# A change to a kernel

A Trainium2 kernel in raw Bass. Each change is traced through the code before it is run; then its result is given, and at the end why.

## The inputs

From the reference program:

~~~python
kernel_name = 'mk_hybrid_d2_jaxref_r8_187ce4'
~~~

The reference program's inputs, by name, type and shape:

~~~text
L0_attn_a_X: float32 [4, 512, 128]
L0_attn_a_Wq: float32 [128, 1024]
L0_attn_a_Wk: float32 [128, 256]
L0_attn_a_Wv: float32 [128, 256]
L0_attn_a_Wpost: float32 [1024, 128]
L0_attn_b_Wq: float32 [128, 256]
L0_attn_b_Wk: float32 [128, 256]
L0_attn_b_Wv: float32 [128, 128]
L0_attn_b_Wo: float32 [128, 128]
L0_attn_b_lambda_q1: float32 [8]
L0_attn_b_lambda_k1: float32 [8]
L0_attn_b_lambda_q2: float32 [8]
L0_attn_b_lambda_k2: float32 [8]
L0_attn_b_gamma: float32 [128]
L0_attn_b_beta: float32 [128]
L0_ffn_W_r: float32 [128, 128]
L0_ffn_W_k: float32 [128, 128]
L0_ffn_W_v: float32 [128, 128]
L0_ffn_mu_r: float32 [128]
L0_ffn_mu_k: float32 [128]
L1_attn_a_cpe1_w: float32 [128, 1, 3]
L1_attn_a_cpe1_b: float32 [128]
L1_attn_a_norm1_g: float32 [128]
L1_attn_a_norm1_b: float32 [128]
L1_attn_a_in_w: float32 [128, 128]
L1_attn_a_in_b: float32 [128]
L1_attn_a_actp_w: float32 [128, 128]
L1_attn_a_actp_b: float32 [128]
L1_attn_a_dwc_w: float32 [128, 1, 3]
L1_attn_a_dwc_b: float32 [128]
L1_attn_a_qk_w: float32 [128, 256]
L1_attn_a_qk_b: float32 [256]
L1_attn_a_lepe_w: float32 [128, 1, 3]
L1_attn_a_lepe_b: float32 [128]
L1_attn_a_out_w: float32 [128, 128]
L1_attn_a_out_b: float32 [128]
L1_attn_a_cpe2_w: float32 [128, 1, 3]
L1_attn_a_cpe2_b: float32 [128]
L1_attn_a_norm2_g: float32 [128]
L1_attn_a_norm2_b: float32 [128]
L1_attn_a_fc1_w: float32 [128, 512]
L1_attn_a_fc1_b: float32 [512]
L1_attn_a_fc2_w: float32 [512, 128]
L1_attn_a_fc2_b: float32 [128]
L1_attn_b_wq_w: float32 [128, 128]
L1_attn_b_wq_b: float32 [128]
L1_attn_b_wk_w: float32 [128, 128]
L1_attn_b_wk_b: float32 [128]
L1_attn_b_wv_w: float32 [128, 128]
L1_attn_b_wv_b: float32 [128]
L1_attn_b_wo_w: float32 [128, 128]
L1_attn_b_wo_b: float32 [128]
L1_ffn_w_router: float32 [128, 8]
L1_ffn_w_gating: float32 [128, 8]
L1_ffn_w_gate: float32 [8, 128, 512]
L1_ffn_w_up: float32 [8, 128, 512]
L1_ffn_w_down: float32 [8, 512, 128]
~~~

## The kernel

This version passes the check below. Parts that the changes do not touch are left out, as marked.

~~~python
from contextlib import ExitStack
import numpy as np
import concourse.bass as bass
from concourse import mybir
P = 128
C = 128
B = 4
T = 512
N = B * T
NT = N // P
TPC = T // P
HH = 4
D8 = 8
DA = 64
NE = 8
FF = 512
FB = FF // P
UNITS = HH * TPC
LEAD_A = 3
LEAD_N = 8
SPLIT8 = 3
ROWS8 = SPLIT8 * SPLIT8 * D8
SHIFT8 = 96
NSH = 2 * HH
EPS = 1e-5
F32 = mybir.dt.float32
BF16 = mybir.dt.bfloat16
ALU = mybir.AluOpType
ACT = mybir.ActivationFunctionType
AX = mybir.AxisListType
W_COLS = [
    ("a_wq", 1024), ("a_wk", 256), ("a_wv", 256), ("a_wpost", 1024),
    ("b_wq", 256), ("b_wk", 256), ("b_wv", 128), ("b_wo", 1024),
    ("c_wq", 128), ("c_wk", 128), ("c_wv", 128), ("c_wo", 512), ("c_vb", 128),
    ("f_wr", 128), ("f_wk", 128), ("f_wv", 128),
    ("m_in", 128), ("m_actp", 128), ("m_qk", 256), ("m_out", 128), ("m_fc1", 512), ("m_fc2", 512),
    ("e_route", 16), ("lam", 4 * D8),
]
K_COLS = [("ident", 128), ("mean", 128), ("rope", 128), ("ropeT", 128), ("block", 128), ("pick", 6)]
V_COLS = [
    "f_mur", "f_muk", "c_qb", "c_kb", "c_ob", "b_gamma", "b_beta",
    "cpe1_w0", "cpe1_w1", "cpe1_w2", "cpe1_b", "n1_g", "n1_b", "in_b", "actp_b",
    "dwc_w0", "dwc_w1", "dwc_w2", "dwc_b", "q_b", "k_b", "lepe_w0", "lepe_w1", "lepe_w2", "lepe_b",
    "out_b", "cpe2_w0", "cpe2_w1", "cpe2_w2", "cpe2_b", "n2_g", "n2_b",
    "fc1_b0", "fc1_b1", "fc1_b2", "fc1_b3", "fc2_b", "odd", "zero", "eps", "tiny",
]
LAMBDA_INIT = 0.8 - 0.6 * float(np.exp(-0.3 * 11))
def offsets(cols):
    at, out = 0, {}
    for name, n in cols:
        out[name] = (at, n)
        at += n
    return out, at
def few(g, n):
    return isinstance(g, int) and g < n
def run_groups(eng, ng, body, head=2, tail=2):
    loops = (ng - head - tail) // 3
    for g in range(head):
        body(g, g % 3, g // 3)
    with eng.Fori(0, loops) as t:
        for q in range(head, head + 3):
            body(3 * t + q, q % 3, t + q // 3)
    for g in range(3 * loops + head, ng):
        body(g, g % 3, g // 3)
def build(nc, x_in, wts, cst, vec, moe_w, stack_const, ident_bf, out):
    wofs, wn = offsets(W_COLS)
    kofs, kn = offsets(K_COLS)
    with ExitStack() as ctx:
        def sb(name, shape, dt=F32):
            return ctx.enter_context(nc.sbuf_tensor(name, shape, dt))
        sems = {}
        def sem(name):
            if name not in sems:
                sems[name] = ctx.enter_context(nc.semaphore(name))
            return sems[name]
        def dram(name, shape, dt):
            return nc.dram_tensor(name, shape, dt, kind="Internal").ap()
# ... lines 78 to 98 left out
        osum = sq[:, 0:2 * T].rearrange("p (s t) -> p s t", s=2)
        osum3 = sq[:, 0:3 * T].rearrange("p (s t) -> p s t", s=3)
        n_inv = std[:, 2 * T:3 * T]
        onorm = std[:, 0:2 * T].rearrange("p (s t) -> p s t", s=2)
        maskrow = sq[:, N // 2:N].bitcast(BF16)
        mx = sb("mx", [P, UNITS])
# ... lines 105 to 109 left out
        ps = ctx.enter_context(nc.psum_tensor("ps", [P, 8, T], F32))
        def w(name, a=0, n=None):
            o, full = wofs[name]
            return wsb[:, o + a:o + a + (full - a if n is None else n)]
        def k(name):
            o, n = kofs[name]
            return ksb[:, o:o + n]
        def v(name):
            i = V_COLS.index(name)
            return vsb[:, i:i + 1]
        def ch(t, c):
            return t[:, c * T:(c + 1) * T]
        def bf_view(at, n):
            return arena[:, at:at + n // 2].bitcast(BF16)
# ... lines 124 to 148 left out
        def link(dve, ins):
            dchain[0] += 1
            ins.then_inc(sem("dve_chain"), 1)
            dve.wait_ge(sem("dve_chain"), dchain[0])
        def stage_end(eng, s):
            eng.drain().then_inc(sem("stage_done"), 1)
            eng.wait_ge(sem("stage_done"), 5 * s)
# ... lines 156 to 173 left out
        def ln_act(act, i, dst):
            for c in range(B):
                act.wait_ge(sem("ln_cent"), B * i + c + 1)
                nc.scalar.activation(ch(sq, c), ch(dst, c), ACT.Square).then_inc(sem("ln_sq"), 1)
            for c in range(B):
                act.wait_ge(sem("ln_var"), B * i + c + 1)
                nc.scalar.activation(dev[:, TPC * c:TPC * (c + 1)], bankB[c][:, 0:TPC], ACT.Sqrt, bias=v("eps")) \
                    .then_inc(sem("ln_std"), 1)
# ... lines 182 to 196 left out
        def conv_dve(dve, dst, src, c, center, left, right, bias):
            d, s = ch(dst, c), ch(src, c)
            link(dve, nc.vector.tensor_scalar(d, s, v(center), v(bias), ALU.mult, ALU.add))
            link(dve, nc.vector.scalar_tensor_tensor(d[:, 1:T], s[:, 0:T - 1], v(left), d[:, 1:T], ALU.mult, ALU.add))
            return nc.vector.scalar_tensor_tensor(d[:, 0:T - 1], s[:, 1:T], v(right), d[:, 0:T - 1],
                                                  ALU.mult, ALU.add)
        x_tok = sq[:, :].rearrange("p (t c) -> p t c", t=NT)
        def load_sp(sp):
            sp.dma_start(x_tok, x_in.rearrange("b (t p) c -> p (b t) c", p=P)).then_inc(sem("x_loaded"), 16)
            sp.dma_start(ksb[:, :], cst).then_inc(sem("const_loaded"), 16)
            sp.dma_start(vsb[:, :], vec).then_inc(sem("const_loaded"), 16)
            sp.dma_start(identb[:, :], ident_bf).then_inc(sem("const_loaded"), 16)
            sp.dma_start(wsb[:, :], wts).then_inc(sem("weights_loaded"), 16)
            sp.dma_start(moe[:, :, :, :], moe_w).then_inc(sem("moe_loaded"), 16)
            sp.wait_ge(sem("x_loaded"), 16)
            sp.wait_ge(sem("const_loaded"), 48)
        def load_pe(pe):
            pe.wait_ge(sem("x_loaded"), 16)
            pe.wait_ge(sem("const_loaded"), 48)
            for t in range(NT):
                nc.tensor.transpose(ps[:, t // TPC, (t % TPC) * P:(t % TPC + 1) * P], x_tok[:, t, :],
                                    k("ident")).then_inc(sem("x_turned"), 1)
        def load_act(act):
            for c in range(B):
                act.wait_ge(sem("x_turned"), TPC * (c + 1))
                nc.scalar.activation(ch(x, c), bankA[c], ACT.Copy).then_inc(sem("x_set"), 1)
        NQA, NKA = 8, 2
        NPA = NQA + NKA
        def aproj_pe(pe):
            ln_pe(pe, 0, x)
            pe.wait_ge(sem("weights_loaded"), 16)
            for b in range(B):
                pe.wait_ge(sem("ln_out"), b + 1)
                for j in range(NPA):
# ... lines 231 to 233 left out
                    if n >= 8:
                        pe.wait_ge(sem("a_lo"), n - 7)
                    lhs = w("a_wq", j * P, P) if j < NQA else w("a_wk", (j - NQA) * P, P)
                    nc.tensor.matmul(ps[:, n % 8, :], lhs, ch(xn, b), start=True, stop=True).then_inc(sem("a_proj"), 1)
            for t in range(NT):
                n = NPA * B + t
                if t < 8:
                    pe.wait_ge(sem("a_lo"), n - 7)
                else:
                    pe.wait_ge(sem("a_vset"), t - 7)
                nc.tensor.matmul(ps[:, n % 8, 0:HH * DA], xn[:, t * P:(t + 1) * P], w("a_wv"), start=True,
                                 stop=True).then_inc(sem("a_vproj"), 1)
        def aproj_act(act):
            ln_act(act, 0, xn)
            for n in range(NPA * B):
                act.wait_ge(sem("a_proj"), n + 1)
                if n >= 4:
                    act.wait_ge(sem(f"a_put{n % 4}"), 16 * (n // 4))
                    act.wait_ge(sem("a_lo"), n - 3)
                nc.scalar.activation(parts_out[:, n % 4, 0, :], ps[:, n % 8, :], ACT.Copy).then_inc(sem("a_hi"), 1)
            for t in range(NT):
                act.wait_ge(sem("a_vproj"), t + 1)
                nc.scalar.activation(v_wide[:, t, :], ps[:, (NPA * B + t) % 8, 0:HH * DA],
                                     ACT.Copy).then_inc(sem("a_vset"), 1)
        def aproj_dve(dve):
            ln_dve(dve, 0, x, xn)
            for n in range(NPA * B):
                dve.wait_ge(sem("a_hi"), n + 1)
                if n >= 4:
                    dve.wait_ge(sem(f"pool_put{n % 4}"), 16 * (n // 4))
                nc.vector.tensor_tensor(parts_out[:, n % 4, 1, :], ps[:, n % 8, :], parts_out[:, n % 4, 0, :],
                                        ALU.subtract).then_inc(sem("a_lo"), 1)
        def a_store(eng, part, ready, put):
            for n in range(NPA * B):
                b, j = n // NPA, n % NPA
                eng.wait_ge(sem(ready), n + 1)
                if j < NQA:
                    dst = a_q[HH * b + j // 2, part, :, 2 * (j % 2):2 * (j % 2) + 2, :].rearrange("d h t -> h d t")
                else:
                    g = HH * b + 2 * (j - NQA)
                    dst = a_k[g:g + 2, part, :, :]
                eng.dma_start(dst, parts_out[:, n % 4, part, :]).then_inc(sem(f"{put}{n % 4}"), 16)
        def aproj_sp(sp):
            a_store(sp, 0, "a_hi", "a_put")
            for t in range(NT):
                sp.wait_ge(sem("a_vset"), t + 1)
                b, i = t // TPC, t % TPC
                sp.dma_start(a_v[HH * b:HH * b + HH, :, i, :].rearrange("g p d -> p g d"),
                             v_wide[:, t, :].rearrange("p (g d) -> p g d", g=HH)).then_inc(sem("a_vput"), 16)
            for i in range(4):
                sp.wait_ge(sem(f"a_put{i}"), 16 * NPA * B // 4)
            sp.wait_ge(sem("a_vput"), 16 * NT)
        def aproj_pool(pool):
            for c in range(B):
                pool.wait_ge(sem("ln_out"), c + 1)
                nc.gpsimd.tensor_tensor(ch(x, c), ch(x, c), ch(xn, c), ALU.add).then_inc(sem("x_plus_n"), 1)
            a_store(pool, 1, "a_lo", "pool_put")
            for i in range(4):
                pool.wait_ge(sem(f"pool_put{i}"), 16 * NPA * B // 4)
        NGA = 16
        def aload(sp, g, m):
            s = sem(f"a_got{m}")
            sp.dma_start(st_a[m], a_q[bass.ds(g, 1), 0].rearrange("g d h t -> g d (h t)").broadcast_to([2, DA, HH * T])).then_inc(s, 16)
            sp.dma_start(st_b[m][0:DA], a_q[bass.ds(g, 1), 1].rearrange("g d h t -> (g d) h t")).then_inc(s, 16)
            sp.dma_start(ka[m], a_k[bass.ds(g, 1)].rearrange("g a d t -> (g a d) t")).then_inc(s, 16)
            sp.dma_start(st_c[m][0:DA], a_k[bass.ds(g, 1), 0].rearrange("g d t -> d g t")
                         .broadcast_to([DA, HH, T])).then_inc(s, 16)
            sp.dma_start(va[m][:, :, DA:2 * DA], a_v[bass.ds(g, 1)].rearrange("g p k d -> (g p) k d")).then_inc(s, 16)
        def a_sp(sp):
# ... lines 303 to 306 left out
            aload(sp, 1, 1)
            def body(g, m, o):
                if isinstance(g, int) and g + 2 >= NGA:
                    return
                if not (isinstance(g, int) and g == 0):
                    sp.wait_ge(sem("a_av"), UNITS * g)
                aload(sp, g + 2, (m + 2) % 3)
            run_groups(sp, NGA, body)
            sp.wait_ge(sem("a_sel"), 48)
        def a_pe(pe):
            def pass1(m, u, slot):
                h, i = u // TPC, u % TPC
                q = slice(i * P, (i + 1) * P)
                nc.tensor.matmul(score[slot], st_a[m][:, h, q], ka[m], start=True, stop=False)
                nc.tensor.matmul(score[slot], st_b[m][0:DA, h, q], st_c[m][0:DA, h, :], start=False,
                                 stop=True).then_inc(sem("a_s"), 1)
            def values(g, m, u, first):
                h, i = u // TPC, u % TPC
                pe.wait_ge(sem("a_exp"), UNITS * g + u + 1)
                if i == 0 and not (first and h < 2):
                    pe.wait_ge(sem("a_oset"), HH * g + h - 1)
                o = DA if h % 2 == 0 else 0
                nc.tensor.matmul(o_bank[h % 2], va[m][:, i, o:o + P], pbuf[:, u % 4, :], start=(i == 0),
                                 stop=(i == TPC - 1)).then_inc(sem("a_av"), 1)
            def turn_sums(g, pair):
                pe.wait_ge(sem("a_oset"), HH * g + 2 * pair + 2)
                for i in range(TPC):
                    for j in range(2):
                        last = nc.tensor.matmul(sh_bank[:, 2 * i + j:2 * i + j + 1], osum[:, j, i * P:(i + 1) * P],
                                                k("pick")[:, HH + j:HH + j + 1], start=True, stop=True)
                last.then_inc(sem("a_sums"), 1)
            def spread(g, pair):
                pe.wait_ge(sem("a_rec"), 2 * g + pair + 1)
                for i in range(TPC):
                    for j in range(2):
                        last = nc.tensor.matmul(sh_bank[DA * j:DA * j + DA, i * P:(i + 1) * P],
                                                rsum[:, 2 * i + j:2 * i + j + 1].broadcast_to([P, DA]), k("ident"),
                                                start=True, stop=True)
                last.then_inc(sem("a_spread"), 1)
            def project(g, m, pair, first):
                if pair == 0:
                    pe.wait_ge(sem("a_wset"), g + 1)
                    if not first:
                        pe.wait_ge(sem("a_add"), g)
                pe.wait_ge(sem("a_norm"), HH * g + 2 * pair + 2)
                nc.tensor.matmul(pr_bank, wog[:, m, pair * P:(pair + 1) * P], onorm[:, pair, :],
                                 start=(pair == 0), stop=(pair == 1)).then_inc(sem("a_pr"), 1)
            def turn_shift(g):
                pe.wait_ge(sem("a_shift"), g + 1)
                for i in range(TPC):
                    last = nc.tensor.matmul(sh_bank[0:NSH, i * P:(i + 1) * P], shift[:, i, :, :], identb[:, :],
                                            start=True, stop=True)
                last.then_inc(sem("a_turn"), 1)
            pe.wait_ge(sem("a_got0"), 80)
            for u in range(UNITS + LEAD_A):
# ... lines 362 to 366 left out
                pass1(u // UNITS, u % UNITS, u % 2)
            def body(g, m, o):
                first = isinstance(g, int) and g == 0
                if first:
                    pe.wait_ge(sem("a_sel"), 48)
                    pe.wait_ge(sem("a_ones"), 1)
                for u in range(UNITS):
                    h, i = u // TPC, u % TPC
                    ahead, u1 = 1 + (u + LEAD_A) // UNITS, (u + LEAD_A) % UNITS
                    if not (isinstance(g, int) and g + ahead >= NGA):
                        if u1 == 0:
                            pe.wait_ge(sem(f"a_got{(m + 2) % 3}"), 80 * (o + (m + 2) // 3 + 1))
                        pe.wait_ge(sem("a_max"), UNITS * (g + ahead) + u1 - 1)
                        pass1((m + ahead) % 3, u1, u1 % 2)
                    if i == 0:
                        pe.wait_ge(sem("a_shset"), HH * g + h + 1)
                    if not (first and u < 2):
                        pe.wait_ge(sem("a_exp"), UNITS * g + u - 1)
                    q = slice(i * P, (i + 1) * P)
                    nc.tensor.matmul(tscore[u % 2], ka[m][:, q], st_a[m][:, h, :], start=True, stop=False)
                    nc.tensor.matmul(tscore[u % 2], st_c[m][0:DA + NSH, h, q], st_b[m][0:DA + NSH, h, :],
                                     start=False, stop=True).then_inc(sem("a_t"), 1)
                    if u >= 1:
                        values(g, m, u - 1, first)
                    elif not first:
                        values(g - 1, (m + 2) % 3, UNITS - 1, False)
                    if not first and u == 3:
                        pe.wait_ge(sem("a_shset"), HH * g + HH)
                        turn_sums(g - 1, 1)
                    if not first and u == 5:
                        spread(g - 1, 1)
                    if not first and u == 7:
                        project(g - 1, (m + 2) % 3, 1, first)
                    if u == 11:
                        if first:
                            pe.wait_ge(sem("a_shset"), HH)
                        turn_sums(g, 0)
                    if u == 13:
                        spread(g, 0)
                    if u == 15:
                        project(g, m, 0, first)
                        if not (isinstance(g, int) and g == NGA - 1):
                            turn_shift(g + 1)
# ... lines 410 to 414 left out
        def a_act(act):
            def shifts(g, m):
                act.wait_ge(sem("a_turn"), g + 1)
                for h in range(HH):
                    nc.scalar.activation(st_b[m][DA:DA + NSH, h, :], sh_bank[0:NSH, :], ACT.Copy) \
                        .then_inc(sem("a_shset"), 1)
            shifts(0, 0)
            def copy_out(g, h, first):
                act.wait_ge(sem("a_av"), UNITS * g + TPC * h + TPC)
                if not (first and h < 2):
                    act.wait_ge(sem("a_norm"), HH * g + h - 1)
                nc.scalar.activation(osum[:, h % 2, :], o_bank[h % 2], ACT.Copy).then_inc(sem("a_oset"), 1)
            def body(g, m, o):
                first = isinstance(g, int) and g == 0
                for u in range(UNITS):
                    act.wait_ge(sem("a_t"), UNITS * g + u + 1)
                    if not (first and u < 4):
                        act.wait_ge(sem("a_av"), UNITS * g + u - 3)
                    nc.scalar.activation(pbuf[:, u % 4, :], tscore[u % 2], ACT.Exp, scale=DA ** -0.5) \
                        .then_inc(sem("a_exp"), 1)
                    if u == 1 and not first:
                        copy_out(g - 1, 3, False)
                    if u == 7:
                        copy_out(g, 0, first)
                    if u == 9:
                        copy_out(g, 1, first)
                    if u == 14:
                        copy_out(g, 2, first)
                if not (isinstance(g, int) and g == NGA - 1):
                    shifts(g + 1, (m + 1) % 3)
            run_groups(act, NGA, body)
            copy_out(NGA - 1, 3, False)
        def a_dve(dve):
            def row_max(n, u):
                dve.wait_ge(sem("a_s"), n)
                h, i = u // TPC, u % TPC
                nc.vector.reduce_max(mx[:, i * HH + h:i * HH + h + 1], score[u % 2], AX.X).then_inc(sem("a_max"), 1)
            def negate(n, g):
                dve.wait_ge(sem("a_max"), n)
                m3 = mx[:, :].rearrange("p (i h) -> p i h", i=TPC)
                nc.vector.tensor_scalar(shift[:, :, 0, :], m3, -1.0, None, ALU.mult).then_inc(sem("a_shift_hi"), 1)
                dve.wait_ge(sem("a_shift_hi"), g + 1)
                nc.vector.scalar_tensor_tensor(shift[:, :, 1, :], m3, -1.0, shift[:, :, 0, :], ALU.mult,
                                               ALU.subtract).then_inc(sem("a_shift"), 1)
                dve.wait_ge(sem("a_shift"), g + 1)
            def add(g):
                dve.wait_ge(sem("a_pr"), 2 * g + 2)
                at = (g // HH) * T
                nc.vector.tensor_tensor(x[:, bass.ds(at, T)], x[:, bass.ds(at, T)], pr_bank, ALU.add) \
                    .then_inc(sem("a_add"), 1)
            def recip(g, pair):
                dve.wait_ge(sem("a_sums"), 2 * g + pair + 1)
                nc.vector.reciprocal(rsum[:, 0:2 * TPC], sh_bank[:, 0:2 * TPC]).then_inc(sem("a_rec"), 1)
            def norm(g, pair, first):
                dve.wait_ge(sem("a_spread"), 2 * g + pair + 1)
                if not first:
                    dve.wait_ge(sem("a_pr"), 2 * g + pair - 1)
                for j in range(2):
                    r = slice(DA * j, DA * j + DA)
                    nc.vector.tensor_tensor(onorm[r, pair, :], osum[r, j, :], sh_bank[r, :], ALU.mult) \
                        .then_inc(sem("a_norm"), 1)
            for u in range(UNITS + LEAD_A):
                if u == UNITS:
                    negate(UNITS, 0)
                row_max(u + 1, u % UNITS)
            def body(g, m, o):
                first = isinstance(g, int) and g == 0
                for u in range(UNITS):
                    ahead, u1 = 1 + (u + LEAD_A) // UNITS, (u + LEAD_A) % UNITS
                    if not (isinstance(g, int) and g + ahead >= NGA):
                        row_max(UNITS * (g + ahead) + u1 + 1, u1)
                        if u1 == UNITS - 1:
                            negate(UNITS * (g + 2), g + 1)
                    if not first and u == 4:
                        recip(g - 1, 1)
                    if not first and u == 6:
                        norm(g - 1, 1, isinstance(g, int) and g == 1)
                    if not first and u == 8:
                        add(g - 1)
                    if u == 12:
                        recip(g, 0)
                    if u == 14:
                        norm(g, 0, first)
            run_groups(dve, NGA, body)
            recip(NGA - 1, 1)
            norm(NGA - 1, 1, False)
            add(NGA - 1)
        def a_pool(pool):
            for m in range(3):
                nc.gpsimd.memset(va[m][:, :, 0:DA], 1.0)
                last = nc.gpsimd.memset(va[m][:, :, 2 * DA:3 * DA], 1.0)
            last.then_inc(sem("a_ones"), 1)
            def body(g, m, o):
                if not (isinstance(g, int) and g < 3):
                    pool.wait_ge(sem("a_pr"), 2 * g - 4)
                kv = g % HH
                nc.gpsimd.tensor_copy(wog[:, m, :], wsb[:, bass.ds(kv * (2 * P) + wofs["a_wpost"][0], 2 * P)]) \
                    .then_inc(sem("a_wset"), 1)
            run_groups(pool, NGA, body, 3, 0)
        class Narrow:
            def __init__(self, n, ln, tensors, groups_per_batch, heads, bias, masked, before):
                self.n, self.ln, self.tensors, self.gpb = n, ln, tensors, groups_per_batch
                self.heads, self.bias, self.masked = heads, bias, masked
                self.ng = B * groups_per_batch
                self.before = before
                self.pool_base = 4 * NPA * B if before is None else before.pool_base + 4 * before.np
                self.np = 2 * tensors * B
            def s(self, name):
                return sem(f"n_{name}")
            def base(self, name):
                if self.before is None:
                    return 0
                e = self.before
                if name[:3] == "got":
                    return 96 * len(range(int(name[3]), e.ng, 3))
                if name[:3] == "put":
                    return 32 * (e.np // 4)
                once = {"mask": 1, "maskput": 16, "rows": 96, "ones": 1, "vproj": NT, "vset": NT}
                if name in once:
                    return once[name]
                if name in ("proj", "full", "rest", "mid", "hi", "lo"):
                    return e.np
                return e.ng * {"s": UNITS, "max": UNITS, "t": UNITS, "exp": UNITS, "shset": HH, "av": TPC,
                               "gath": 16, "recput": 16, "recgot": 16}.get(name, 1)
            def proj(self, idx):
                b, j = idx // (2 * self.tensors), idx % (2 * self.tensors)
                kind, tj = ("q", j) if j < self.tensors else ("k", j - self.tensors)
                return b, kind, tj
            def proj_pe(self, pe):
# ... lines 544 to 560 left out
                def middle(idx):
                    act.wait_ge(self.s("rest"), self.base("rest") + idx + 1)
                    nc.scalar.activation(parts_out[:, idx % 4, 1, :], ch(pb[1], idx % 4), ACT.Copy) \
                        .then_inc(self.s("mid"), 1)
# ... lines 565 to 574 left out
            def proj_dve(self, dve):
# ... lines 576 to 586 left out
                for t in range(NT):
                    dve.wait_ge(self.s("vproj"), self.base("vproj") + t + 1)
                    src = ps[:, 6 + t % 2, 0:C]
                    if self.n == "c":
                        nc.vector.tensor_tensor(v_narrow[:, t, :], src, w("c_vb"), ALU.add).then_inc(self.s("vset"), 1)
                    else:
                        nc.vector.tensor_copy(v_narrow[:, t, :], src).then_inc(self.s("vset"), 1)
                if self.masked:
                    dve.wait_ge(sem("ln_out"), B * self.ln + B)
                    nc.vector.tensor_scalar(maskrow[0:1, :], xn[0:1, :], 0.0, -3e38, ALU.is_equal, ALU.mult) \
                        .then_inc(self.s("mask"), 1)
                else:
                    nc.vector.memset(maskrow[0:1, :], 0.0).then_inc(self.s("mask"), 1)
                    lam = w("lam").rearrange("p (a d) -> p a d", a=4)
# ... lines 601 to 612 left out
            def proj_sp(self, sp):
                for idx in range(self.np):
                    b, kind, tj = self.proj(idx)
                    dst = n_q if kind == "q" else n_k
                    g = self.gpb * b + HH * tj
                    for part, ready in ((0, "hi"), (1, "mid")):
# ... lines 619 to 632 left out
            def proj_pool(self, pool):
                for m in range(3):
                    last = nc.gpsimd.memset(vn[m][:, :, :, :], 1.0)
                if not self.masked:
                    for c in range(B):
                        last = nc.gpsimd.memset(ch(acc_narrow, c), 0.0)
                last.then_inc(self.s("ones"), 1)
                for idx in range(self.np):
                    pool.wait_ge(self.s("mid"), self.base("mid") + idx + 1)
                    pool.wait_ge(sem(f"pool_put{idx % 4}"), self.pool_base + 16 * (idx // 4))
                    nc.gpsimd.tensor_tensor(parts_out[:, idx % 4, 2, :], ch(pb[1], idx % 4), parts_out[:, idx % 4, 1, :],
                                            ALU.subtract).then_inc(self.s("lo"), 1)
                    b, kind, tj = self.proj(idx)
                    dst = n_q if kind == "q" else n_k
                    g = self.gpb * b + HH * tj
                    pool.wait_ge(self.s("lo"), self.base("lo") + idx + 1)
# ... lines 649 to 665 left out
            def invert(self, sp, g, m):
                sp.wait_ge(self.s("oset"), self.base("oset") + g + 1)
                sp.dma_start(rsum, osum3[D8:P:32, m, :]) \
                    .then_inc(self.s("gath"), 16)
                sp.wait_ge(self.s("rec"), self.base("rec") + g + 1)
                sp.dma_start(n_rec.rearrange("j (c k) -> (j c) k", k=UNITS), rsum).then_inc(self.s("recput"), 16)
                sp.wait_ge(self.s("recput"), self.base("recput") + 16 * (g + 1))
                sp.dma_start(n_inv, n_rec.unsqueeze(1).broadcast_to([HH, P // HH, T])).then_inc(self.s("recgot"), 16)
            def main_sp(self, sp):
                self.load(sp, 0, 0)
                self.load(sp, 1, 1)
                def body(g, m, o):
                    if not (isinstance(g, int) and g + 2 >= self.ng):
                        if not few(g, 1):
                            sp.wait_ge(self.s("t"), self.base("t") + UNITS * g)
                        self.load(sp, g + 2, (m + 2) % 3)
                    if not few(g, 1):
                        self.invert(sp, g - 1, (m + 2) % 3)
                run_groups(sp, self.ng, body)
                self.invert(sp, self.ng - 1, (self.ng - 1) % 3)
            def main_pe(self, pe):
                def pass1(m, u):
                    i, h = u // HH, u % HH
                    nc.tensor.matmul(n_score[(m + u) % 3], st_a[m][0:ROWS8 + 2, h, i * P:(i + 1) * P],
                                     st_c[m][0:ROWS8 + 2, h, :], start=True, stop=True).then_inc(self.s("s"), 1)
                def values(g, m, i, first):
                    pe.wait_ge(self.s("exp"), self.base("exp") + UNITS * g + HH * (i + 1))
                    if i == 0:
                        pe.wait_ge(self.s("vst"), self.base("vst") + g + 1)
                        if not first:
                            pe.wait_ge(self.s("oset"), self.base("oset") + g)
                    for h in range(HH):
                        last = nc.tensor.matmul(n_o[32 * h:32 * h + 32, :], vn[m][:, i, h, :],
                                                pbuf[:, HH * (i % 2) + h, :], start=(i == 0), stop=(i == TPC - 1))
                    last.then_inc(self.s("av"), 1)
                def project(g, m):
                    pe.wait_ge(self.s("norm"), self.base("norm") + g + 1)
                    nc.tensor.matmul(n_x, wog[:, m, 0:P], onorm[:, 0, :], start=True, stop=True) \
                        .then_inc(self.s("pr"), 1)
                def turn_shift(g):
                    pe.wait_ge(self.s("shift"), self.base("shift") + g + 1)
                    for i in range(TPC):
                        last = nc.tensor.matmul(n_x[0:NSH, i * P:(i + 1) * P], shift[:, i, :, :], identb[:, :],
                                                start=True, stop=True)
                    last.then_inc(self.s("turn"), 1)
                pe.wait_ge(self.s("got0"), self.base("got0") + 96)
                for u in range(UNITS + LEAD_N):
                    if u >= 3:
                        pe.wait_ge(self.s("max"), self.base("max") + u - 2)
                    if u == UNITS:
                        turn_shift(0)
                        pe.wait_ge(self.s("got1"), self.base("got1") + 96)
                    pass1(u // UNITS, u % UNITS)
                def body(g, m, o):
                    first = isinstance(g, int) and g == 0
                    for u in range(UNITS):
                        i, h = u // HH, u % HH
                        ahead, u1 = 1 + (u + LEAD_N) // UNITS, (u + LEAD_N) % UNITS
                        if not (isinstance(g, int) and g + ahead >= self.ng):
                            if u1 == 0:
                                got = f"got{(m + 2) % 3}"
                                pe.wait_ge(self.s(got), self.base(got) + 96 * (o + (m + 2) // 3 + 1))
                            pe.wait_ge(self.s("max"), self.base("max") + UNITS * (g + ahead) + u1 - 2)
                            pass1((m + ahead) % 3, u1)
                        if i == 0:
                            pe.wait_ge(self.s("shset"), self.base("shset") + HH * g + h + 1)
                        if not (first and u < 3):
                            pe.wait_ge(self.s("exp"), self.base("exp") + UNITS * g + u - 2)
                        nc.tensor.matmul(n_tscore[(m + u) % 3], st_c[m][0:SHIFT8 + NSH, h, i * P:(i + 1) * P],
                                         st_a[m][0:SHIFT8 + NSH, h, :], start=True, stop=True).then_inc(self.s("t"), 1)
                        if u == 1 and not first:
                            values(g - 1, (m + 2) % 3, TPC - 1, False)
                        if h == 2 and i >= 1:
                            values(g, m, i - 1, first)
                        if u == 5 and not few(g, 2):
                            project(g - 2, (m + 1) % 3)
                        if u == 10 and not (isinstance(g, int) and g == self.ng - 1):
                            if not few(g, 2):
                                pe.wait_ge(self.s("add"), self.base("add") + g - 1)
                            turn_shift(g + 1)
                run_groups(pe, self.ng, body, 3)
                n = self.ng
                values(n - 1, (n - 1) % 3, TPC - 1, False)
                project(n - 2, (n - 2) % 3)
                pe.wait_ge(self.s("add"), self.base("add") + n - 1)
                project(n - 1, (n - 1) % 3)
            def main_act(self, act):
                def shift_row(g, m, h):
                    act.wait_ge(self.s("turn"), self.base("turn") + g + 1)
                    nc.scalar.activation(st_a[m][SHIFT8:SHIFT8 + NSH, h, :], n_x[0:NSH, :], ACT.Copy) \
                        .then_inc(self.s("shset"), 1)
                for h in range(HH):
                    shift_row(0, 0, h)
                def copy_out(g, m):
                    act.wait_ge(self.s("av"), self.base("av") + TPC * g + TPC)
                    if not few(g, 3):
                        act.wait_ge(self.s("norm"), self.base("norm") + g - 2)
                    nc.scalar.activation(osum3[:, m, :], n_o, ACT.Copy).then_inc(self.s("oset"), 1)
                def body(g, m, o):
                    first = isinstance(g, int) and g == 0
                    for u in range(UNITS):
                        act.wait_ge(self.s("t"), self.base("t") + UNITS * g + u + 1)
                        if u % HH == 0 and not (first and u < 2 * HH):
                            act.wait_ge(self.s("av"), self.base("av") + TPC * g + u // HH - 1)
                        nc.scalar.activation(pbuf[:, u % 8, :], n_tscore[(m + u) % 3], ACT.Exp, scale=D8 ** -0.5) \
                            .then_inc(self.s("exp"), 1)
                        if u == 3 and not first:
                            copy_out(g - 1, (m + 2) % 3)
                        if u in (11, 12) and not (isinstance(g, int) and g == self.ng - 1):
                            for h in (0, 1) if u == 11 else (2, 3):
                                shift_row(g + 1, (m + 1) % 3, h)
                run_groups(act, self.ng, body, 4)
                copy_out(self.ng - 1, (self.ng - 1) % 3)
            def main_dve(self, dve):
                def row_max(n, m, u):
                    dve.wait_ge(self.s("s"), self.base("s") + n)
                    nc.vector.reduce_max(mx[:, u:u + 1], n_score[(m + u) % 3], AX.X).then_inc(self.s("max"), 1)
                def negate(n, g):
                    dve.wait_ge(self.s("max"), self.base("max") + n)
                    m3 = mx[:, :].rearrange("p (i h) -> p i h", i=TPC)
                    nc.vector.tensor_scalar(shift[:, :, 0, :], m3, -1.0, None, ALU.mult).then_inc(self.s("shift_hi"), 1)
                    dve.wait_ge(self.s("shift_hi"), self.base("shift_hi") + g + 1)
                    nc.vector.scalar_tensor_tensor(shift[:, :, 1, :], m3, -1.0, shift[:, :, 0, :], ALU.mult,
                                                   ALU.subtract).then_inc(self.s("shift"), 1)
                    dve.wait_ge(self.s("shift"), self.base("shift") + g + 1)
                def recip(g):
                    dve.wait_ge(self.s("gath"), self.base("gath") + 16 * (g + 1))
                    nc.vector.reciprocal(rsum, rsum).then_inc(self.s("rec"), 1)
                def norm(g, m, first):
                    dve.wait_ge(self.s("recgot"), self.base("recgot") + 16 * (g + 1))
                    if not first:
                        dve.wait_ge(self.s("pr"), self.base("pr") + g)
                    nc.vector.tensor_tensor(onorm[:, 0, :], osum3[:, m, :], n_inv, ALU.mult) \
                        .then_inc(self.s("norm"), 1)
                def add(g):
                    dve.wait_ge(self.s("pr"), self.base("pr") + g + 1)
                    at = (g // self.gpb) * T
                    dst = x if self.masked else acc_narrow
                    nc.vector.tensor_tensor(dst[:, bass.ds(at, T)], dst[:, bass.ds(at, T)], n_x, ALU.add) \
                        .then_inc(self.s("add"), 1)
                for u in range(UNITS + LEAD_N):
                    if u == UNITS:
                        negate(UNITS, 0)
                    row_max(u + 1, u // UNITS, u % UNITS)
                def body(g, m, o):
                    first = isinstance(g, int) and g == 0
                    for u in range(UNITS):
                        ahead, u1 = 1 + (u + LEAD_N) // UNITS, (u + LEAD_N) % UNITS
                        if not (isinstance(g, int) and g + ahead >= self.ng):
                            row_max(UNITS * (g + ahead) + u1 + 1, (m + ahead) % 3, u1)
                            if u1 == UNITS - 1:
                                negate(UNITS * (g + 2), g + 1)
                        if u == 3 and not few(g, 2):
                            norm(g - 2, (m + 1) % 3, isinstance(g, int) and g == 2)
                        if u == 7 and not few(g, 2):
                            add(g - 2)
                        if u == 8 and not first:
                            recip(g - 1)
                run_groups(dve, self.ng, body, 3)
                n = self.ng
                norm(n - 2, (n - 2) % 3, False)
                add(n - 2)
                recip(n - 1)
                norm(n - 1, (n - 1) % 3, False)
                add(n - 1)
            def main_pool(self, pool):
                def body(g, m, o):
                    b = g // self.gpb
                    gb = g % self.gpb
                    if not (isinstance(g, int) and g < 3):
                        pool.wait_ge(self.s("pr"), self.base("pr") + g - 2)
                    vt = ub[0]
                    if self.masked:
                        src = vt[:, bass.ds(b * T + gb * (HH * D8), (TPC - 1) * C + HH * D8)]
                        for i in range(TPC):
                            nc.gpsimd.tensor_copy(vn[m][:, i, :, 0:D8],
                                                  src[:, i * C:i * C + HH * D8].rearrange("p (h d) -> p h d", h=HH))
                    else:
                        src = vt[:, bass.ds(b * T + gb * (2 * D8), (TPC - 1) * C + 2 * D8)]
                        for i in range(TPC):
                            for s2 in range(2):
                                nc.gpsimd.tensor_copy(
                                    vn[m][:, i, :, 0:D8].rearrange("p (h s) d -> p h s d", s=2)[:, :, s2, :],
                                    src[:, i * C:i * C + 2 * D8].rearrange("p (h d) -> p h d", h=2))
                    nc.gpsimd.tensor_copy(wog[:, m, 0:P], wsb[:, bass.ds(gb * P + wofs[f"{self.n}_wo"][0], P)]) \
                        .then_inc(self.s("vst"), 1)
                run_groups(pool, self.ng, body, 3, 0)
        att_b = Narrow("b", 2, 2, 8, 2, {"q": "zero", "k": "zero"}, False, None)
        att_c = Narrow("c", 9, 1, 4, 4, {"q": "c_qb", "k": "c_kb"}, True, att_b)
        def bnorm_dve(dve):
            ln_dve(dve, 3, acc_narrow, pb[0], "b_gamma", "b_beta")
            for c in range(B):
                dve.wait_ge(sem("ln_out"), B * 3 + c + 1)
                nc.vector.tensor_tensor(ch(x, c), ch(x, c), ch(pb[0], c), ALU.add).then_inc(sem("bnorm_add"), 1)
        def mix_pe(pe, r, i):
            ln_pe(pe, i, x)
            for c in range(B):
                pe.wait_ge(sem("mix_r_in"), B * r + c + 1)
                nc.tensor.matmul(bankA[c], w("f_wr"), ch(tmp[0], c), start=True, stop=True).then_inc(sem("mix_r"), 1)
                pe.wait_ge(sem("mix_k_in"), B * r + c + 1)
                nc.tensor.matmul(bankB[c], w("f_wk"), ch(tmp[1], c), start=True, stop=True).then_inc(sem("mix_k"), 1)
            for c in range(B):
                pe.wait_ge(sem("mix_sq"), B * r + c + 1)
                nc.tensor.matmul(bankB[c], w("f_wv"), ch(tmp[3], c), start=True, stop=True).then_inc(sem("mix_v"), 1)
        def mix_act(act, r, i):
            ln_act(act, i, xn)
            for c in range(B):
                act.wait_ge(sem("mix_r"), B * r + c + 1)
                nc.scalar.activation(ch(tmp[2], c), bankA[c], ACT.Sigmoid).then_inc(sem("mix_sig"), 1)
                act.wait_ge(sem("mix_k"), B * r + c + 1)
                nc.scalar.activation(ch(tmp[3], c), bankB[c], ACT.Relu).then_inc(sem("mix_relu"), 1)
                act.wait_ge(sem("mix_relu"), B * r + c + 1)
                nc.scalar.activation(ch(tmp[3], c), ch(tmp[3], c), ACT.Square).then_inc(sem("mix_sq"), 1)
        def mix_dve(dve, r, i):
            ln_dve(dve, i, x, xn)
            for j, mu in enumerate(("f_mur", "f_muk")):
                link(dve, nc.vector.tensor_scalar(small[:, 24 + j:25 + j], v(mu), -1.0, 1.0, ALU.mult, ALU.add))
            for c in range(B):
                dve.wait_ge(sem("ln_out"), B * i + c + 1)
                for j, (mu, name) in enumerate((("f_mur", "mix_r_in"), ("f_muk", "mix_k_in"))):
# ... lines 886 to 895 left out
        EQ, EK = ub
        KF = pb[0]
        TOK = pb[1]
        KT = [parts_out[:, 2 * j:2 * j + 2, :, :].rearrange("p a b t -> p (a b t)").bitcast(F32)[:, 0:T]
              for j in range(2)]
        mats = osum[:, 0, :]
        kvs = osum[:, 1, :]
        rkv = onorm[:, 0, :]
        def sub(t, c):
            return t[:, c * P:(c + 1) * P]
# ... lines 906 to 946 left out
            def fc2(n):
                c, f = n // FB, n % FB
                pe.wait_ge(sem("l_gelu"), n + 1)
                nc.tensor.matmul(bankB[c], w("m_fc2", f * P, P), pbuf[:, n % 8, :], start=(f == 0),
                                 stop=(f == FB - 1)).then_inc(sem("l_fc2"), 1)
# ... lines 952 to 1060 left out
        NU = NE * FB
        def moe_pe(pe, r, i):
# ... lines 1063 to 1070 left out
            with pe.Fori(0, B) as c:
                cc = c + B * r
                def weights(e):
                    if e == 0:
                        pe.wait_ge(sem("e_cwc"), cc + 1)
                    else:
                        pe.wait_ge(sem("e_xs"), cc * NE + e)
                    for j in range(TPC):
                        last = nc.tensor.matmul(w_bank[:, j * P:(j + 1) * P],
                                                cwc[:, j * NE + e:j * NE + e + 1].broadcast_to([P, P]), k("ident"),
                                                start=True, stop=True)
                    last.then_inc(sem("e_w"), 1)
                def down(n):
                    e, f = n // FB, n % FB
                    pe.wait_ge(sem("e_hid"), cc * NU + n + 1)
                    nc.tensor.matmul(y_bank, moe[:, 2, e, f * P:(f + 1) * P], hid[n % 4], start=(n == 0),
                                     stop=(n == NU - 1)).then_inc(sem("e_down"), 1)
# ... lines 1088 to 1137 left out
                def scaled(e):
                    dve.wait_ge(sem("e_w"), cc * NE + e + 1)
                    nc.vector.tensor_tensor(xs[e % 2], xn[:, at], w_bank, ALU.mult).then_inc(sem("e_xs"), 1)
# ... lines 1141 to 1153 left out
        def out_pe(pe):
            for t in range(NT):
                nc.tensor.transpose(ps[:, t // TPC, (t % TPC) * P:(t % TPC + 1) * P], x[:, t * P:(t + 1) * P],
                                    k("ident")).then_inc(sem("y_turned"), 1)
        def out_act(act):
            for c in range(B):
                act.wait_ge(sem("y_turned"), TPC * (c + 1))
                nc.scalar.activation(ch(sq, c), bankA[c], ACT.Copy).then_inc(sem("y_set"), 1)
        def out_sp(sp):
            for c in range(B):
                sp.wait_ge(sem("y_set"), c + 1)
                sp.dma_start(out[c].rearrange("(t p) c -> p t c", p=P),
                             ch(sq, c).rearrange("p (t c) -> p t c", t=TPC)).then_inc(sem("y_out"), 16)
            sp.wait_ge(sem("y_out"), 16 * B)
# ... lines 1168 to 1243 left out
        def _(dve):
# ... lines 1245 to 1266 left out
            for c in range(B):
                dve.wait_ge(att_c.s("add"), att_c.base("add") + att_c.ng)
                nc.vector.tensor_scalar(ch(x, c), ch(x, c), v("c_ob"), None, ALU.add).then_inc(sem("c_bias"), 1)
            stage_end(dve, 12)
# ... lines 1271 to 1322 left out
def kernel(**inputs):
# ... lines 1324 to 1328 left out
    def narrow(wt, tensors):
        return wt.reshape(C, tensors, 4, HH, D8).transpose(0, 1, 2, 4, 3).reshape(C, -1)
    def narrow_vec(b):
        return b.reshape(4, HH, D8).transpose(0, 2, 1).reshape(-1)
    def out_rows(wt, groups, per_head):
        o = np.zeros((P, groups, C), np.float32)
        for g in range(groups):
            for j in range(HH):
                hd = (HH * g + j) // per_head
                o[32 * j:32 * j + D8, g] = wt[hd * D8:(hd + 1) * D8]
        return o.reshape(P, -1)
# ... lines 1340 to 1379 left out
    aps = [nc.dram_tensor(n, t.shape, mybir.dt.from_np(t.dtype), kind="ExternalInput").ap() for n, t in arrays.items()]
    out = nc.dram_tensor("out", (B, T, C), F32, kind="ExternalOutput").ap()
# ... lines 1382 to 1385 left out
~~~

## The check

Each version is built for the chip and then run in the instruction-level simulator with its race detector on. The run must end, and the outputs must be finite and agree with the reference within bounds. A version can fail by a data race, a semaphore race, a deadlock, NaN or inf, wrong values, a read of memory that it has not written, or a refusal by the build. The simulator fills memory that was never written with NaN and refuses most reads of bytes that still belong to an earlier tile.

## Change 1, to the kernel above

~~~diff
--- before.py
+++ after.py
@@ -18,6 +18,7 @@
 UNITS = HH * TPC
 LEAD_A = 3
 LEAD_N = 8
+RECIP_AT, PROJECT_AT, ADD_AT, TURN_AT = 9, 7, 10, 12
 SPLIT8 = 3
 ROWS8 = SPLIT8 * SPLIT8 * D8
 SHIFT8 = 96
@@ -737,9 +738,9 @@
                             values(g - 1, (m + 2) % 3, TPC - 1, False)
                         if h == 2 and i >= 1:
                             values(g, m, i - 1, first)
-                        if u == 5 and not few(g, 2):
+                        if u == PROJECT_AT and not few(g, 2):
                             project(g - 2, (m + 1) % 3)
-                        if u == 10 and not (isinstance(g, int) and g == self.ng - 1):
+                        if u == TURN_AT and not (isinstance(g, int) and g == self.ng - 1):
                             if not few(g, 2):
                                 pe.wait_ge(self.s("add"), self.base("add") + g - 1)
                             turn_shift(g + 1)
@@ -771,8 +772,8 @@
                             .then_inc(self.s("exp"), 1)
                         if u == 3 and not first:
                             copy_out(g - 1, (m + 2) % 3)
-                        if u in (11, 12) and not (isinstance(g, int) and g == self.ng - 1):
-                            for h in (0, 1) if u == 11 else (2, 3):
+                        if u in (TURN_AT + 1, TURN_AT + 2) and not (isinstance(g, int) and g == self.ng - 1):
+                            for h in (0, 1) if u == TURN_AT + 1 else (2, 3):
                                 shift_row(g + 1, (m + 1) % 3, h)
                 run_groups(act, self.ng, body, 4)
                 copy_out(self.ng - 1, (self.ng - 1) % 3)
@@ -789,14 +790,10 @@
                                                    ALU.subtract).then_inc(self.s("shift"), 1)
                     dve.wait_ge(self.s("shift"), self.base("shift") + g + 1)
                 def recip(g):
+                    if not few(g, 1):
+                        dve.wait_ge(self.s("norm"), self.base("norm") + g)
                     dve.wait_ge(self.s("gath"), self.base("gath") + 16 * (g + 1))
                     nc.vector.reciprocal(rsum, rsum).then_inc(self.s("rec"), 1)
-                def norm(g, m, first):
-                    dve.wait_ge(self.s("recgot"), self.base("recgot") + 16 * (g + 1))
-                    if not first:
-                        dve.wait_ge(self.s("pr"), self.base("pr") + g)
-                    nc.vector.tensor_tensor(onorm[:, 0, :], osum3[:, m, :], n_inv, ALU.mult) \
-                        .then_inc(self.s("norm"), 1)
                 def add(g):
                     dve.wait_ge(self.s("pr"), self.base("pr") + g + 1)
                     at = (g // self.gpb) * T
@@ -815,25 +812,24 @@
                             row_max(UNITS * (g + ahead) + u1 + 1, (m + ahead) % 3, u1)
                             if u1 == UNITS - 1:
                                 negate(UNITS * (g + 2), g + 1)
-                        if u == 3 and not few(g, 2):
-                            norm(g - 2, (m + 1) % 3, isinstance(g, int) and g == 2)
-                        if u == 7 and not few(g, 2):
+                        if u == RECIP_AT and not first:
+                            recip(g - 1)
+                        if u == ADD_AT and not few(g, 2):
                             add(g - 2)
-                        if u == 8 and not first:
-                            recip(g - 1)
                 run_groups(dve, self.ng, body, 3)
-                n = self.ng
-                norm(n - 2, (n - 2) % 3, False)
-                add(n - 2)
-                recip(n - 1)
-                norm(n - 1, (n - 1) % 3, False)
-                add(n - 1)
+                add(self.ng - 2)
+                recip(self.ng - 1)
+                add(self.ng - 1)
             def main_pool(self, pool):
-                def body(g, m, o):
+                def norm(g, m, first):
+                    pool.wait_ge(self.s("recgot"), self.base("recgot") + 16 * (g + 1))
+                    if not first:
+                        pool.wait_ge(self.s("pr"), self.base("pr") + g)
+                    nc.gpsimd.tensor_tensor(onorm[:, 0, :], osum3[:, m, :], n_inv, ALU.mult) \
+                        .then_inc(self.s("norm"), 1)
+                def operands(g, m):
                     b = g // self.gpb
                     gb = g % self.gpb
-                    if not (isinstance(g, int) and g < 3):
-                        pool.wait_ge(self.s("pr"), self.base("pr") + g - 2)
                     vt = ub[0]
                     if self.masked:
                         src = vt[:, bass.ds(b * T + gb * (HH * D8), (TPC - 1) * C + HH * D8)]
@@ -849,7 +845,17 @@
                                     src[:, i * C:i * C + 2 * D8].rearrange("p (h d) -> p h d", h=2))
                     nc.gpsimd.tensor_copy(wog[:, m, 0:P], wsb[:, bass.ds(gb * P + wofs[f"{self.n}_wo"][0], P)]) \
                         .then_inc(self.s("vst"), 1)
-                run_groups(pool, self.ng, body, 3, 0)
+                operands(0, 0)
+                def body(g, m, o):
+                    if not few(g, 2):
+                        norm(g - 2, (m + 1) % 3, few(g, 3))
+                    if not (isinstance(g, int) and g == self.ng - 1):
+                        if not few(g, 2):
+                            pool.wait_ge(self.s("pr"), self.base("pr") + g - 1)
+                        operands(g + 1, (m + 1) % 3)
+                run_groups(pool, self.ng, body, 3)
+                for g in (self.ng - 2, self.ng - 1):
+                    norm(g, g % 3, False)
         att_b = Narrow("b", 2, 2, 8, 2, {"q": "zero", "k": "zero"}, False, None)
         att_c = Narrow("c", 9, 1, 4, 4, {"q": "c_qb", "k": "c_kb"}, True, att_b)
         def bnorm_dve(dve):
~~~

### Trace

1. The hunks, in order.
   - Constants RECIP_AT=9, PROJECT_AT=7, ADD_AT=10, TURN_AT=12.
   - PE: `project(g - 2)` moves from u=5 to u=7 and `turn_shift(g + 1)` from u=10 to u=12. Both write `n_x` (PSUM) and touch `pr`, `turn`, `add`.
   - ACT: `shift_row` moves from u=11, 12 to u=13, 14. It reads `n_x` and writes `st_a` rows 96 to 103.
   - DVE: `recip` gains a wait on `norm`, `norm` leaves the engine, and `add` moves to u=10.
   - Pool: `norm` arrives (`onorm`, `osum3`, `n_inv`), and `operands` runs one group ahead on `vn[(m+1)%3]` and `wog[:, (m+1)%3]`. The tail becomes 2, and two norms follow the loop.

2. Counts and slots. For b, ng = 4·8 = 32; for c, ng = 16. Pool head 3, tail 2: b has loops (32-5)//3 = 9, so g = 0..2, 3..29, then 30, 31 as integers. For c there are 3 loops: 0..2, 3..11, then 12..15. No loop value reaches ng-1, so the integer test in `body` is sufficient. `operands` runs for 0 and then 1..ng-1, giving `vst` ng increments. `norm` runs for 0..ng-3 inside and ng-2, ng-1 after, again ng, which agrees with `base`. Slots: (m+1)%3 equals both (g-2)%3 and (g+1)%3, as needed.

3. Is the new Pool operation legal? `onorm` and `n_inv` are slices of `std`, and `osum3` of `sq`. These are SBUF tiles: the gather and return DMAs already address `osum3` and `n_inv`, and the Trainium skill's PSUM page says DMA cannot reach PSUM. GpSimd is barred from PSUM, and `n_x` and `n_o` stay with DVE, ACT and PE. Shapes are [128, 512] throughout. Multiplication is elementwise, so each Q7 core stays on its own partitions.

4. Does Pool read finished data? `norm(g)` waits `recgot` ≥ 16(g+1). SP issues that DMA after `rec`, and `invert` began with `oset` ≥ g+1, so ACT's `osum3[:, g%3, :]` is complete through the chain. `n_o` is filled by four 32-partition matmuls, and `n_inv` by [HH, 32, T] = 128 rows, so no unwritten byte enters the multiply.

5. Can the next return DMA overwrite `n_inv` while Pool reads it? The former protection was DVE program order, which the diff removes. Return DMA g follows `rec` g+1, and `recip(g)` now waits `norm` ≥ g, meaning norm(g-1) has finished. Trips: recip(0) has `few(0, 1)` and skips; recip(1) at body 1+1 waits 1; recip(31) waits 31, supplied by norm(30) after the Pool loop. The same chain keeps two `recgot` DMAs out of flight together: recgot(g) follows norm(g-1), which itself waited recgot(g-1). The partial-increment hazard described for shared DMA semaphores therefore does not open.

6. `onorm` overwrite: `norm(g)` waits `pr` ≥ g, so project(g-1) has read it. norm(0) alone skips, by `few(g, 3)` at g=2; g=3 is already a register value and gives norm(1) waiting `pr` ≥ 1. PE's `project(g)` waits `norm` ≥ g+1. For `osum3`, copy_out(g) waits `norm` ≥ g-2, that is norm(g-3), the previous user of that slot; the gather of that slot finished earlier in the same chain.

7. `vn` and `wog` overwrite: in body g, operands(g+1) reuses the slot of group g-2. It waits `pr` ≥ g-1, which is project(g-2). values(g-2, 3) is at PE body g-1, u=1, ahead of project(g-2), and the tensor-engine page has matmuls complete in program order. At g=2 this is `pr` ≥ 1 before writing slot 0; g=0 and g=1 fill fresh slots 1 and 2 after operands(0).

8. Could the new Pool order deadlock? PE needs `vst` g+1 at body g, u=6. operands(g) is in Pool body g-1, after norm(g-3) and project(g-3), the latter at PE body g-1, u=7. Middle trip g=10: PE u=7 project(8) needs norm(8), which needs recgot(8), hence rec(8) from DVE body 9, u=9. That recip needs norm(7) from Pool body 9, which needs rec(7) from DVE body 8 and project(6) from PE body 8. Every edge goes backwards.

9. DVE at body 10, u=9 waits gath(9) and norm(8). gath(9) needs ACT's copy_out(9) at u=3, which needs values(9, 3) at PE u=1. Meanwhile PE's pass1 at u=12 needs row maxima only through DVE u=9, issued before `recip`. PE turn_shift at u=12 waits `add` ≥ 9, supplied by add(8) at DVE u=10, whose `pr` ≥ 9 came at PE u=7. DVE u=10's row_max uses a pass1 at PE u=10. No edge closes a circle.

10. ACT: u=13 first waits t of u=13, issued by PE after its u=12 turn. PE u=15 asks for exps only through u=12, and the next body's u=0 needs `shset` from ACT u=13. The sequence advances. For g=0 and g=1 the turn has no `add` wait and no project precedes it.

11. Does `n_x` keep one user at a time? project(g-2) at u=7 overwrites the shift rows that ACT copied; PE has waited `shset` to 4g+4 by u=3. The turn at u=12 follows `add` g-1, so DVE has finished reading the projection. ACT reads only after `turn`. In the tail, project(n-2), then `add` ≥ n-1, then project(n-1).

12. Tail: Pool norm(n-2) uses rec(n-2) from DVE body n-1, u=9. DVE's add(n-2) follows project(n-2), recip(n-1) waits norm(n-2) and gath(n-1), then norm(n-1), project(n-1), add(n-1). No wait lacks its increment. The accumulator's add-to-add dependence still passes through PE, because turn_shift and the tail wait on `add` before the later project.

13. `shift` and `mx` are untouched in DVE order: negate(g+1) at u=7 follows scores issued on PE after turn_shift(g) at u=12 of body g-1. The bodies of `load` and `proj_*` are left out; the diff leaves them alone.

14. Weighing: no fault emerged. The riskiest new access is Pool's read of `n_inv` against the next return DMA, closed by `dve.wait_ge(self.s("norm"), self.base("norm") + g)` in `recip`. The forecast is a pass, with small remaining doubt over the left-out lines.

Verdict before the run: it passes the check (chance of passing: 90 in 100).

### Result

The version failed with a data race.

~~~text
PsumBankConflict: PSUM bank conflict (core 0): PE WRITE(ps) and the earlier DVE READ(ps) both use PSUM bank 7, partitions 0-31, and nothing orders them: the earlier instruction is DVE instruction #1195 and engine PE is only synchronized with DVE instructions through #1194.
Prior Instruction I-5974 : DVE TensorTensor wait:S[n_pr]>=30 out=[dt.float32@u_buf_set+3584:[[4096, 128], [1, 512]]] in=[dt.float32@u_buf_set+3584:[[4096, 128], [1, 512]], dt.float32@ps_set+3584:[[4096, 128], [1, 512]]] op=AluOpType.add  update:S[n_add]++1
Current Instruction I-10624 :  PE Matmult wait:S[n_norm]>=31 out=[dt.float32@ps_set+3584:[[4096, 128], [1, 512]]] in=[dt.float32@std_set:[[2048, 128], [1, 512]], dt.float32@xn_set:[[2048, 128], [1, 128]]] start_tensor_calc=True stop_tensor_calc=True tile_size=(128, 128) tile_position=(0, 0)  update:S[n_pr]++1
~~~

## Trying a fix

The earlier instruction is DVE's add in `add(29)`: its wait is `n_pr` >= 30, and it reads `n_x` in PSUM bank 7. The later one is PE's `project(30)`, waiting `n_norm` >= 31 and overwriting `n_x`. For att_b, `ng` is 32. `add(29)` runs in DVE body 31; `project(n - 2)` follows PE's loop. Inside the loop `turn_shift` waits on `add` before the next project, but body 31 makes no turn. Previously `norm(n - 2)` ran on DVE after `add(n - 3)`, so the `norm` wait covered that read. Moving `norm` to Pool removed this order, while `recip(30)` at u=9 precedes the add at u=10. PE must wait `add` >= n - 2 before the tail's first project; a wait there leaves Pool free. Both Narrow stages share the line; the last project already waits.

~~~diff
--- before.py
+++ after.py
@@ -748,4 +748,5 @@
                 n = self.ng
                 values(n - 1, (n - 1) % 3, TPC - 1, False)
+                pe.wait_ge(self.s("add"), self.base("add") + n - 2)
                 project(n - 2, (n - 2) % 3)
                 pe.wait_ge(self.s("add"), self.base("add") + n - 1)
~~~

The thirtieth `add` increment is `add(29)`, so the new wait orders its read of `n_x` before `project(30)`, and `add(30)` behind `add(29)`. It cannot close a circle: `add(29)` needs only `project(29)` from PE body 31 and `recip(30)`, whose `norm(29)` and gather come earlier. In-loop projects each follow a turn that waited on `add`. att_c gets the same wait at n = 16. The remaining doubt is a second race hidden in left-out lines. Chance of passing: 91 in 100.

The patched version passed the check.

The run confirms that the added wait closes the reported conflict and that no hidden fault showed; the patched version was not run on a chip. The patch cures the fault: both Narrow tails share the line, and the moves to Pool and the new positions stay. PE gives up only the freedom to start `project(n - 2)` before `add(n - 3)` ends. "In-loop projects each follow a turn that waited on `add`" is false for project(0): with `few(1, 2)` true, its turn has no such wait, and no add precedes it.

## Why change 1 failed

The rule that decides the case is the message's, and the Trainium skill's PSUM page agrees: guard a bank by semaphore, since the chip neither arbitrates nor stalls. Before the change, DVE's program order behind the older add made the `norm` wait cover that read too. Body 30's turn waits `add` ≥ 29, which covers only `add(28)`. The missing order is real on a chip, but two DMAs and Pool's multiply lie between `recip(30)` and the matmul, so a collision may be rare (not run).

The trace in hindsight. Step 12 went wrong: "turn_shift and the tail wait on `add` before the later project". It assumed that every later project is preceded by a turn or by the tail's wait, though the condition `not (isinstance(g, int) and g == self.ng - 1)` stands in the turn's hunk. With g=31 there is no turn, and the tail's only `add` wait stood after `project(n - 2, ...)`.

Step 11 ended with "project(n-2), then `add` ≥ n-1, then project(n-1)" without asking what orders add(n-3) before project(n-2). Its question, one user at a time for `n_x`, was the right one, but the tail was only listed, not tested.

Step 5 noticed that moving `norm` removes DVE program order, yet applied this to `n_inv` alone. The printed old body has `add(g - 2)` at u=7 and the DVE tail opens with `norm(n - 2, ...)`; that order made `norm` ≥ 31 imply `add(29)`. The new order, `recip` at u=9 and `add` at u=10, shows it is lost.

To carry over. When an operation moves to another engine, list for each waiter on its semaphore the earlier instructions of the old engine that the wait also covered, and recheck each one in every trip and the tail, above all in the first and last trips, where a conditional wait may be skipped.
